# Two group-normalised image self-attention blocks with decomposed relative position bias

A Trainium2 kernel in Tile, and a series of changes to it. Each change is traced through the code, then its result is given.

The kernel runs two attention layers over four images, six head pairs per image and eight query blocks per pair, as one loop of `units` under `tc.manual_schedule(engines=ENGINES)`, which keeps each engine's work in written order. PE forms the products with shared partial sums. VectorE drains most PSUM results, takes the row minimum of the negated scores and transposes; ScalarE does the exponentials and most scaling; Pool builds biases and operand differences. Work for later pairs, the previous image's output projection and the next image's loads are interleaved, partly through the queues `early`, `later`, `at_start`, `at_sums` and `at_stats`. These half-rows (`xn`, `attn`, `os3`, `ox`, `oy`, `or`, `res`, streams and table parts) share tag `u` with `UNITS` slots. Tile's dependencies and slot releases order the engines against each other.

## The inputs

The reference program's inputs, by name, type and shape:

~~~text
x: float32 [4, 32, 32, 768]
L0_conv_Wqkv: float32 [768, 2304]
L0_conv_Wproj: float32 [768, 768]
L0_conv_bproj: float32 [768]
L0_conv_rel_pos_h: float32 [63, 64]
L0_conv_rel_pos_w: float32 [63, 64]
L1_conv_qkv_w: float32 [2304, 768]
L1_conv_qkv_b: float32 [2304]
L1_conv_proj_w: float32 [768, 768]
L1_conv_proj_b: float32 [768]
L1_conv_rel_pos_h: float32 [27, 64]
L1_conv_rel_pos_w: float32 [27, 64]
~~~

## The kernel

This version passes the check below.

~~~python
from contextlib import ExitStack
import concourse.bass as bass
import concourse.tile as tile
from concourse import mybir
from concourse._compat import with_exitstack
FP = mybir.dt.float32
AF = mybir.ActivationFunctionType
ALU = mybir.AluOpType
ENGINES = {getattr(mybir.EngineType, e) for e in ("PE", "DVE", "Activation", "Pool", "SP")}
P = 128
B, HW, C = 4, 32, 768
S = HW * HW
NH, D = 12, 64
NC = C // P
NT = S // P
NG, GS = 32, C // 32
EPS = 1e-5
SCALE = D ** -0.5
HALF = 512
LAYERS = 2
NP = NH // 2
FULL = 2 * HW - 1
BIG = 3.0e38
NB = NC // 2
WIDE = HW + 4
ROWS = (slice(0, D), slice(D, P))
UNITS = 35
@with_exitstack
def attention_blocks(ctx: ExitStack, tc: tile.TileContext, a: dict, out: bass.AP):
    nc = tc.nc
    PSUM = bass.MemoryType.PSUM
    const = ctx.enter_context(tc.tile_pool(name="const", bufs=1))
    wpool = ctx.enter_context(tc.tile_pool(name="weights", bufs=1))
    wopool = ctx.enter_context(tc.tile_pool(name="wo", bufs=4))
    upool = ctx.enter_context(tc.tile_pool(name="unit", bufs=UNITS))
    qkpool = ctx.enter_context(tc.tile_pool(name="qk", bufs=2))
    vpool = ctx.enter_context(tc.tile_pool(name="v", bufs=3))
    scpool = ctx.enter_context(tc.tile_pool(name="sc", bufs=6))
    tmppool = ctx.enter_context(tc.tile_pool(name="tmp", bufs=1))
    tbpool = ctx.enter_context(tc.tile_pool(name="tb", bufs=2))
    ptpool = ctx.enter_context(tc.tile_pool(name="pt", bufs=2))
    relpool = ctx.enter_context(tc.tile_pool(name="rel", bufs=3))
    spool = ctx.enter_context(tc.tile_pool(name="sums", bufs=NC // 2))
    small = ctx.enter_context(tc.tile_pool(name="small", bufs=4))
    dram = ctx.enter_context(tc.tile_pool(name="scratch", bufs=1, space=bass.MemoryType.DRAM))
    dram4 = ctx.enter_context(tc.tile_pool(name="scratch4", bufs=5, space=bass.MemoryType.DRAM))
    dram2 = ctx.enter_context(tc.tile_pool(name="scratch2", bufs=2, space=bass.MemoryType.DRAM))
    ps_s = ctx.enter_context(tc.tile_pool(name="ps_s", bufs=2, space=PSUM))
    ps_m = ctx.enter_context(tc.tile_pool(name="ps_m", bufs=2, space=PSUM))
    mid = [dram.tile([C, S], FP, tag=f"mid{b}", name=f"mid{b}") for b in range(B)]
    srcs = [[a["x"][b] for b in range(B)], mid]
    dsts = [mid, [out[b] for b in range(B)]]
    images = [(l, b) for l in range(LAYERS) for b in range(B)]
    NI = len(images)
    NPAIR = NI * NP
    def unit(name):
        return upool.tile([P, HALF], FP, tag="u", name=name)
    xn_of = {im: [[None] * NC, [None] * NC] for im in range(NI)}
    w_of, wv_of, wo_of = {}, {}, {}
    def chunk(rows, c):
        return rows.rearrange("(p c) s -> p c s", c=NC)[:, c, :]
    def load_x(im, c, h):
        l, b = images[im]
        xn_of[im][h][c] = unit(f"xn_{im}_{c}_{h}")
        load_half(xn_of[im][h][c], l, b, c, h)
    def load_half(to, l, b, c, h):
        nc.sync.dma_start(out=to, in_=chunk(srcs[l][b], c)[:, h * HALF : (h + 1) * HALF])
    def weights_of(g, name):
        if (g, name) not in w_of:
            n = NC if name in "ac" else NB
            w_of[g, name] = wpool.tile([P, n, P], FP, tag=f"w{name}", name=f"w{name}_{g}")
        return w_of[g, name]
    def load_w(g, name):
        im, pair = divmod(g, NP)
        src = a[f"wqk{images[im][0]}"][pair, "ac".index(name)]
        nc.sync.dma_start(out=weights_of(g, name), in_=src.rearrange("p (c o) -> p c o", c=NC))
    def load_wv(g):
        im, pair = divmod(g, NP)
        w = wpool.tile([P, NC, 2 * P], FP, tag="wv", name=f"wv_{g}")
        wv_of[g] = w, None
        nc.sync.dma_start(
            out=w, in_=a[f"wv{images[im][0]}"][pair // 2].rearrange("p (c o) -> p c o", c=NC)
        )
    def combine(g, stage):
        wa, wc, t1, t2, t4 = (weights_of(g, name) for name in "ac124")
        sub = lambda to, x, y: nc.gpsimd.tensor_tensor(to, x, y, ALU.subtract)
        if stage == 0:
            sub(t1, wc[:, :NB], wa[:, :NB])
            sub(wc[:, :NB], wc[:, NB:], wc[:, :NB])
        else:
            sub(t2, wc[:, NB:], t1)
            sub(t4, wa[:, NB:], t2)
    def combine_values(g, stage):
        w, t2 = wv_of[g]
        sub = lambda to, x, y: nc.gpsimd.tensor_tensor(to, x, y, ALU.subtract)
        w11, w21 = w[:, :NB, :P], w[:, NB:, :P]
        w12, w22 = w[:, :NB, P:], w[:, NB:, P:]
        if stage == 0:
            sub(w11, w12, w11)
            sub(w12, w22, w12)
        else:
            t2 = wpool.tile([P, NB, P], FP, tag="w2", name=f"wv2_{g}")
            wv_of[g] = w, t2
            sub(t2, w22, w11)
            sub(w21, w21, t2)
    same_group = ptpool.tile([P, 2, 4, NT, 2, HW], FP, tag="pt", name="same_group")
    same_group = same_group.rearrange("p n r k h i -> p (n r k h i)")[:, :P]
    nc.gpsimd.memset(same_group, 1.0)
    for sign, base in ((1, 0), (-1, GS // NC - 1)):
        nc.gpsimd.affine_select(
            out=same_group, in_=same_group, pattern=[[-sign * (GS // NC), NG], [0, GS // NC]],
            compare_op=ALU.is_ge, fill=0.0, base=base, channel_multiplier=sign,
        )
    tabs = []
    for l in range(LAYERS):
        tab = const.tile([P, 2, 2 * HW], FP, tag=f"tab{l}", name=f"tab{l}")
        nc.gpsimd.memset(tab, 0.0)
        for i, ax in enumerate("hw"):
            src = a[f"rel{ax}{l}"]
            n = src.shape[1]
            nc.scalar.dma_start(out=tab[:, i, FULL - n : FULL], in_=src)
            if n < FULL:
                nc.scalar.copy(
                    tab[:, i, : FULL - n],
                    tab[:, i, FULL - n : FULL - n + 1].to_broadcast([P, FULL - n]),
                )
        nc.scalar.mul(tab, tab, 1.0 / SCALE)
        tabs.append(tab.rearrange("p a r -> p (a r)"))
    for c in range(NC):
        for h in range(2):
            load_x(0, c, h)
    for name in "ac":
        load_w(0, name)
    load_wv(0)
    bo = []
    for l in range(LAYERS):
        t = const.tile([P, NC], FP, tag=f"bo{l}", name=f"bo{l}")
        nc.sync.dma_start(out=t, in_=a[f"bo{l}"])
        bo.append(t)
    bqkv = const.tile([P, 3, NP], FP, tag="bqkv", name="bqkv")
    nc.sync.dma_start(out=bqkv, in_=a["bqkv1"].rearrange("p (k n) -> p k n", k=3))
    means = const.tile([P, NI, 2], FP, tag="means", name="means")
    half_stats = {}
    def stats(im, c, i, x):
        if im not in half_stats:
            half_stats[im] = small.tile([P, 2 * NC, 6], FP, tag="st", bufs=2, name=f"st_{im}"), set()
        st, done = half_stats[im]
        nc.vector.bn_stats(st[:, 2 * c + i, :], x)
        done.add((c, i))
        if len(done) == 2 * NC:
            nc.vector.bn_aggr(means[:, im, :], st.rearrange("p n s -> p (n s)"))
    def norm_first():
        for c in range(NC):
            for i in range(2):
                stats(0, c, i, xn_of[0][i][c])
        mean, var = means[:, 0, 0:1], means[:, 0, 1:2]
        work = small.tile([P, NC + 2], FP, tag="nrm", bufs=2, name="nrm_0")
        off, part, inv, shift, root, mid = (work[:, k : k + 1] for k in range(6))
        total = ps_m.tile([P, 2, HALF], FP, tag="m", name="groups_0")[:, :, 0]
        spare = ps_m.tile([P, 2, HALF], FP, tag="m", name="spare_0")
        def busy(x):
            nc.tensor.matmul(spare[:, 0, : x.shape[-1]], lhsT=same_group, rhs=x, start=True, stop=True)
        for c in (NB, NB):
            busy(xn_of[0][1][c])
        nc.tensor.matmul(total[:, 0:1], lhsT=same_group, rhs=mean, start=True, stop=True)
        nc.vector.scalar_tensor_tensor(off, total[:, 0:1], -NC / GS, mean, ALU.mult, ALU.add)
        nc.vector.scalar_tensor_tensor(part, off, off, var, ALU.mult, ALU.add)
        for _ in range(2):
            busy(same_group)
        nc.tensor.matmul(total[:, 1:2], lhsT=same_group, rhs=part, start=True, stop=True)
        for _ in range(4):
            busy(same_group)
        nc.vector.tensor_scalar(mid, total[:, 0:1], NC / GS, None, ALU.mult)
        nc.vector.tensor_scalar(inv, total[:, 1:2], NC / GS, EPS, ALU.mult, ALU.add)
        nc.scalar.activation(root, inv, AF.Sqrt)
        nc.vector.reciprocal(inv, root)
        nc.vector.tensor_scalar(shift, mid, inv, -1.0, ALU.mult, ALU.mult)
        def apply(c, h, scalar):
            x = xn_of[0][h][c]
            if scalar:
                nc.scalar.activation(x, x, AF.Identity, bias=shift, scale=inv)
            else:
                nc.vector.tensor_scalar(x, x, inv, shift, ALU.mult, ALU.add)
        def exponential_table():
            nc.scalar.activation(root, shift, AF.Exp, scale=0.0)
        return apply, exponential_table
    turned = [const.tile([P, HW], FP, tag=f"turned{k}", name=f"turned{k}") for k in range(3)]
    for t in turned:
        nc.gpsimd.memset(t, 0.0)
    def norm(im):
        work = small.tile([P, NC + 2], FP, tag="nrm", bufs=2, name=f"nrm_{im}")
        inv, shift, var = (work[:, k : k + 1] for k in range(3))
        w0, w1, w2 = turned
        n = GS // NC
        by_group = lambda x: x.rearrange("p (g k) -> p g k", k=n)
        def spread(to, x):
            total = work[:, : HW // n]
            nc.vector.tensor_reduce(total, by_group(x), mybir.AxisListType.X, ALU.add)
            nc.vector.tensor_scalar(
                by_group(to), total.unsqueeze(2).to_broadcast([P, HW // n, n]), 1.0 / n, None, ALU.mult
            )
        def group_means():
            nc.vector.tensor_copy(w0[:, :2], means[:, im, :])
            nc.vector.transpose(w1, w0)
            spread(w0, w1)
        def squares():
            nc.gpsimd.tensor_tensor(w1, w1, w0, ALU.subtract)
            nc.gpsimd.tensor_tensor(w1, w1, w1, ALU.mult)
        def group_variances():
            spread(w1, w1)
            nc.vector.transpose(w2, w0)
            nc.vector.transpose(w0, w1)
            nc.vector.tensor_scalar(var, w2[:, 1:2], w0[:, 0:1], EPS, ALU.add, ALU.add)
            nc.scalar.activation(inv, var, AF.Sqrt)
        def inverses():
            nc.vector.reciprocal(inv, inv)
            nc.vector.tensor_scalar(shift, w2[:, 0:1], inv, -1.0, ALU.mult, ALU.mult)
        def apply(c, h):
            x = xn_of[im][h][c]
            nc.scalar.activation(x, x, AF.Identity, bias=shift, scale=inv)
        return {6: group_means, 7: group_variances, 0: inverses}, squares, apply
    sum_tiles = {}
    def sums(im, which, c, engine=nc.gpsimd):
        x0, x1 = xn_of[im]
        if which != 1:
            sum_tiles[im, which, c] = spool.tile(
                [P, HALF], FP, tag=f"s{which}", name=f"s{which}_{im}_{c}"
            )
        s = lambda k: sum_tiles[im, k, c]
        to, x, y = {
            1: lambda: (x1[c], x1[c], x1[c + NB]),
            2: lambda: (s(2), x1[c], x0[c]),
            3: lambda: (s(3), x0[c], x1[c]),
            4: lambda: (s(4), x0[c + NB], s(2)),
        }[which]()
        engine.tensor_tensor(to, x, y, ALU.add if which == 1 else ALU.subtract)
    qk_of, v_of, rel_of, t_of = {}, {}, {}, {}
    class Crossed:
        def __init__(self, make):
            self.make, self.parts = make, None
        def part(self):
            self.parts = self.parts or self.make()
            self.last = next(self.parts, None)
        def between(self, scalar=False):
            x = self.last[:, 0:1]
            if scalar:
                nc.scalar.copy(x, x)
                return
            nc.vector.tensor_reduce(x, x, mybir.AxisListType.X, ALU.max)
    def crossed(t, pairs, two, kept=1):
        n = len(pairs)
        for half in range(2):
            for at in range(n):
                at = n - 1 - at if half else at
                for h in range(2):
                    h = h ^ half
                    to, w, x = two(t, pairs[at], h, ROWS[h ^ half])
                    nc.tensor.matmul(
                        to, lhsT=w, rhs=x, start=at == half == 0, stop=at == 0 and half == 1
                    )
            if half == 0:
                yield two(t, pairs[n - 1], 1, slice(0, P))[kept]
    def products(g, kind):
        im, pair = divmod(g, NP)
        wa, wc, t1, t2, t4 = (weights_of(g, name) for name in "ac124")
        x0, x1 = xn_of[im]
        s2, s3, s4 = ([sum_tiles.get((im, k, c)) for c in range(NB)] for k in (2, 3, 4))
        bias = images[im][0] > 0
        if kind == 0:
            for which, tag in enumerate("qk"):
                qk_of[g, which] = qkpool.tile([P, S], FP, tag=tag, name=f"{tag}_{g}")
        q, k = qk_of[g, 0], qk_of[g, 1]
        t = ps_m.tile([P, 2, HALF], FP, tag="m", name=f"pj_{g}_{kind}")
        ops = {
            0: ((wa, x0), (wa[:, NB:], x0[NB:])),
            1: ((t2, s2), (wc, s3)),
            2: ((t1, x1), (t4, x1[NB:])),
            3: ((wc[:, NB:], s4),),
        }[kind]
        if kind == 3:
            w, x = ops[0]
            for c in range(NB):
                for h, rows in enumerate(ROWS):
                    nc.tensor.matmul(
                        t[:, h, :], lhsT=w[rows, c, :], rhs=x[c][rows, :],
                        start=(c == 0), stop=(c == NB - 1),
                    )
        else:
            yield from crossed(t, range(NB), lambda t, c, h, rows: (
                t[:, h, :], ops[h][0][rows, c, :], ops[h][1][c][rows, :]
            ))
        qs = [q[:, :HALF], q[:, HALF:]]
        ks = [k.rearrange("p (a m) -> p a m", a=4)[:, :, i * P : (i + 1) * P] for i in range(2)]
        ts = [t[:, h, :] for h in range(2)]
        turned = lambda x: x.rearrange("p (m a) -> p a m", a=4)
        kept = qs[1].rearrange("p (a m) -> p a m", a=4)
        def add(to, x, y, which=None):
            if which is None or not bias:
                nc.vector.tensor_tensor(to, x, y, ALU.add)
            else:
                nc.vector.scalar_tensor_tensor(
                    to, x, bqkv[:, which, pair : pair + 1], y, ALU.add, ALU.add
                )
        ts = [turned(x) for x in ts]
        if kind == 0:
            nc.scalar.copy(kept, ts[0])
            add(turned(qs[0]), ts[1], kept, 0)
            early_positions.append(lambda: positions(g, 0))
        elif kind == 1:
            add(ks[0], ts[0], kept)
            add(ks[1], ts[1], ks[0])
        elif kind == 2:
            add(turned(qs[1]), ts[1], ks[1], 0)
            add(ks[0], ts[0], ks[0])
            add(ks[1], ts[0], ks[1], 1)
        else:
            add(ks[0], ts[0], ks[0], 1)
            add(ks[0], ts[1], ks[0])
            if g + 1 < NPAIR:
                later.append(lambda: load_w(g + 1, "c"))
    def values(g, kind):
        im = g // NP
        w, w2 = wv_of[g]
        x0, x1 = xn_of[im]
        s2, s3, s4 = ([sum_tiles.get((im, k, c)) for c in range(NB)] for k in (2, 3, 4))
        if kind in (0, 3):
            v_of[g + kind // 3] = vpool.tile([P, NT, P], FP, tag="v", name=f"v_{g + kind // 3}")
        w11, w21 = w[:, :NB, :P], w[:, NB:, :P]
        w12, w22 = w[:, :NB, P:], w[:, NB:, P:]
        blocks = range(4)
        t = ps_m.tile([P, 2, 4, P], FP, tag="m", name=f"pv_{g}_{kind}")
        if kind == 3:
            for b in blocks:
                for c in range(NB):
                    for h, rows in enumerate(ROWS):
                        nc.tensor.matmul(
                            t[:, h, b, :], lhsT=s4[c][rows, b * P : (b + 1) * P], rhs=w22[rows, c, :],
                            start=(b, c) == (0, 0), stop=(b, c) == (3, NB - 1),
                        )
        else:
            ops = {
                0: ((w11, x0), (w21, x0[NB:])),
                1: ((w2, s2), (w12, s3)),
                2: ((w11, x1), (w21, x1[NB:])),
            }[kind]
            yield from crossed(t, [(b, c) for b in blocks for c in range(NB)], lambda t, bc, h, rows: (
                t[:, h, bc[0], :], ops[h][1][bc[1]][rows, bc[0] * P : (bc[0] + 1) * P],
                ops[h][0][rows, bc[1], :],
            ), 2)
        y00, y10 = v_of[g][:, :4], v_of[g][:, 4:]
        if kind:
            y01, y11 = v_of[g + 1][:, :4], v_of[g + 1][:, 4:]
        ts = [t[:, h] for h in range(2)]
        add = lambda to, x, y: nc.vector.tensor_tensor(to, x, y, ALU.add)
        if kind == 0:
            nc.scalar.copy(y10, ts[0])
            add(y00, ts[1], y10)
        elif kind == 3:
            add(y01, ts[0], y10)
            add(y01, ts[1], y01)
        elif kind == 1:
            add(y11, ts[0], y10)
            add(y01, ts[0], y01)
            add(y11, ts[1], y11)
        else:
            add(y10, ts[1], y11)
            add(y01, ts[0], y01)
            add(y11, ts[0], y11)
            if g + 2 < NPAIR:
                later.append(lambda: load_wv(g + 2))
    def positions(g, i):
        l = images[g // NP][0]
        q = qk_of[g, 0]
        if i == 0:
            t_of[g] = dram2.tile([2 * P, HALF], FP, tag="tdr", name=f"tdr_{g}")
        ps = ps_m.tile([P, 2, 4, P], FP, tag="m", name=f"tp_{g}_{i}")
        for j in range(4):
            for h in range(2):
                rows = slice(h * D, (h + 1) * D)
                at = 4 * i + j
                nc.tensor.matmul(
                    ps[:, h, j, :], lhsT=q[rows, at * P : (at + 1) * P], rhs=tabs[l][rows, :],
                    start=True, stop=True,
                )
        t = tmppool.tile([P, 2 * HW, 2, 4], FP, tag="tmp", name=f"t_{g}_{i}")
        nc.scalar.copy(t, ps[:, :, :, 2 * HW :].rearrange("p h j r -> p r h j"))
        raw = tmppool.tile([P, 2, 4, WIDE], FP, tag="raw", name=f"raw_{g}_{i}")
        first = ps[:, :, 0, 2 * HW - WIDE - 4 * 4 * i : 2 * HW - 4 * 4 * i]
        nc.scalar.copy(
            raw, bass.AP(first.tensor, first.offset, [first.ap[0], first.ap[1], [P - 4, 4], [1, WIDE]])
        )
        return lambda: place_positions(g, i, t, raw)
    def place_positions(g, i, t, raw):
        nc.scalar.dma_start(
            out=t_of[g][i * P : (i + 1) * P, :], in_=t.rearrange("p r h j -> p (r h j)")
        )
        both = relpool.tile([P, 2, 2, 4, HW], FP, tag="rel", name=f"rel_{g}_{i}")
        rel, turned = both[:, 0], both[:, 1].rearrange("p h j r -> p (h j r)")
        rel_of[g, i] = rel, turned
        for y in range(4):
            rows = slice(y * HW, (y + 1) * HW)
            nc.scalar.copy(rel[rows], raw[rows, :, :, WIDE - 1 - HW - y : WIDE - 1 - y])
        later.append(lambda: diagonals(g, i))
    def diagonals(g, i):
        td = t_of[g]
        for y in range(4):
            src = bass.AP(
                td.tensor, td.offset + (i * P + HW * y) * HALF + (HW - 1) * 8,
                [[HALF - 8, HW], [1, 8 * HW]],
            )
            (nc.scalar if y % 2 and not g + i else nc.sync).dma_start(
                out=rel_of[g, i][1][y * HW : (y + 1) * HW], in_=src
            )
    sc_of, st_of, tb_of, pt_of, attn_of = {}, {}, {}, {}, {}
    def biases(g, n):
        (rel, turned), m = rel_of[g, n // 4], n % 4
        turned = turned.rearrange("p (l a h j) -> p h j a l", a=4, h=2, j=4)
        for h in range(2):
            sc = scpool.tile([P, HW, HW], FP, tag="sc", name=f"sc_{g}_{n}_{h}")
            sc_of[g, n, h] = sc
            shape = [P, 4, HW, 8]
            nc.gpsimd.tensor_tensor(
                sc.rearrange("p (a k) (u l) -> p a (k u) l", a=4, l=8),
                rel[:, h, m, :].unsqueeze(1).unsqueeze(3).to_broadcast(shape),
                turned[:, h, m].unsqueeze(2).to_broadcast(shape),
                ALU.add,
            )
    def scores(g, n):
        q, k = qk_of[g, 0], qk_of[g, 1]
        ps = [ps_s.tile([P, S], FP, tag="s", name=f"s_{g}_{n}_{h}") for h in range(2)]
        for i in range(2):
            cols = slice(i * HALF, (i + 1) * HALF)
            for h in range(2):
                rows = slice(h * D, (h + 1) * D)
                nc.tensor.matmul(
                    ps[h][:, cols], lhsT=q[rows, n * P : (n + 1) * P], rhs=k[rows, cols],
                    start=True, stop=True,
                )
        return lambda: exponentials(g, n, ps)
    def exponentials(g, n, ps):
        scale = SCALE if g // NP < B else SCALE * SCALE
        st = small.tile([P, 3, 2], FP, tag="sm", name=f"sm_{g}_{n}")
        st_of[g, n] = st
        for h in range(2):
            sc = sc_of[g, n, h].rearrange("p k j -> p (k j)")
            nc.vector.tensor_tensor_reduce(
                out=sc, in0=ps[h], in1=sc, scale=-scale, scalar=BIG, op0=ALU.add, op1=ALU.min,
                accum_out=st[:, 0, h : h + 1],
            )
            nc.scalar.activation(
                sc, sc, AF.Exp, bias=st[:, 0, h : h + 1], scale=-1.0,
                accum_out=st[:, 1, h : h + 1],
            )
    def divide(g, n):
        st = st_of[g, n]
        nc.vector.reciprocal(st[:, 2, :], st[:, 1, :])
        for h in range(2):
            sc = sc_of[g, n, h].rearrange("p k j -> p (k j)")
            nc.scalar.mul(sc, sc, st[:, 2, h : h + 1])
    def turn(g, n):
        tb = tbpool.tile([P, HW, 2, HW], FP, tag="tb", name=f"tb_{g}_{n}")
        for h in range(2):
            nc.vector.transpose(tb[:, :, h, :], sc_of[g, n, h])
        td = dram4.tile([P, S * 2], FP, tag="td", name=f"td_{g}_{n}")
        nc.sync.dma_start(out=td, in_=tb.rearrange("p k h i -> p (k h i)"))
        behind[(2, 1, 1, 0)[n % 4]].append(lambda queue=None: read_back(g, n, td, queue))
    def read_back(g, n, td, queue=None):
        quarter, u = divmod(n, 2)
        if u == 0:
            pt_of[g, quarter] = ptpool.tile(
                [P, 2, 4, NT, 2, HW], FP, tag="pt", name=f"pt_{g}_{quarter}"
            )
        (queue or nc.sync).dma_start(
            out=pt_of[g, quarter][:, u].rearrange("p r k h i -> p r (k h i)"),
            in_=td.rearrange("(r j) (a t) -> (j a) r t", r=4, a=4),
        )
    def weigh(g, quarters):
        if quarters[0] % 2 == 0:
            attn_of.setdefault(g, []).append(unit(f"attn_{g}_{quarters[0] // 2}"))
        n = len(quarters)
        av = ps_m.tile([P, S], FP, tag="m", name=f"av_{g}_{quarters[0]}")[:, : n * 2 * P]
        for at, quarter in enumerate(quarters):
            for k in range(NT):
                for h in range(2):
                    rows = slice(h * D, (h + 1) * D)
                    nc.tensor.matmul(
                        av[rows, at * 2 * P : (at + 1) * 2 * P], lhsT=v_of[g][:, k, rows],
                        rhs=pt_of[g, quarter].rearrange("p n r k h i -> p (n r) k h i")[:, :, k, h, :],
                        start=(k == 0), stop=(k == NT - 1),
                    )
        at = quarters[0] % 2 * 2 * P
        to = attn_of[g][quarters[0] // 2][:, at : at + n * 2 * P]
        im, pair = divmod(g, NP)
        if images[im][0] == 0:
            nc.vector.tensor_copy(to, av)
        else:
            nc.vector.tensor_scalar(to, av, bqkv[:, 2, pair : pair + 1], None, ALU.add)
    CUTS = [0, NC // 2, NC - 1, NC]
    LAST = NI - 1
    tables = {}
    def combined(l, o, stage, held={}):
        if stage == 0:
            tables[l, o] = dram.tile([4, P, NB * P], FP, tag=f"tw{l}_{o}", name=f"tw_{l}_{o}")
            held[l, o] = [unit(f"t{k}_{l}_{o}")[:, : NB * P] for k in range(4)]
            for k, t in enumerate(held[l, o]):
                nc.sync.dma_start(
                    out=t, in_=a[f"wo{l}"][o + k % 2 * NB][:, k // 2 * NB * P : (k // 2 + 1) * NB * P]
                )
            return
        b11, b12, b21, b22 = held[l, o]
        sub = lambda to, x, y: nc.gpsimd.tensor_tensor(to, x, y, ALU.subtract)
        if stage == 1:
            sub(b11, b12, b11)
            sub(b12, b22, b12)
        elif stage == 2:
            sub(b22, b22, b11)
            sub(b21, b21, b22)
        else:
            for k, t in enumerate((b11, b22, b12, b21)):
                nc.sync.dma_start(out=tables[l, o][k], in_=t)
    def single(l, o, which):
        if (l, o) not in tables:
            tables[l, o] = dram.tile([4, P, NB * P], FP, tag=f"tw{l}_{o}", name=f"tw_{l}_{o}")
        raw = lambda k: a[f"wo{l}"][o + k % 2 * NB][:, k // 2 * NB * P : (k // 2 + 1) * NB * P]
        made = lambda k: tables[l, o][k - 1]
        x, y = (unit(f"t{k}_{l}_{o}_{which}")[:, : NB * P] for k in range(2))
        for to, at in zip((x, y), {
            1: lambda: (raw(1), raw(0)), 2: lambda: (raw(3), made(1)),
            4: lambda: (raw(2), made(2)), 3: lambda: (raw(3), raw(1)),
        }[which]()):
            nc.sync.dma_start(out=to, in_=at)
        at_sums.setdefault(here[0] + 2, []).append(
            lambda: nc.gpsimd.tensor_tensor(x, x, y, ALU.subtract)
        )
        at_start.setdefault(here[0] + 3, []).append(
            lambda: nc.sync.dma_start(out=made(which), in_=x)
        )
    order = [
        (im, kind, o) for im in range(LAST)
        for kind, o in ("a0", "a1", "a2", "b0", "b1", "b2", "c0", "c1", "d0", "c2", "d1", "d2")
    ]
    order = [(im, kind, int(o)) for im, kind, o in order]
    order_of = {group: at for at, group in enumerate(order)}
    out_weights = {}
    def fetch_out(at):
        if at >= len(order):
            if at < len(order) + 2:
                fetch(3 + 4 * (at - len(order)))
            return
        im, kind, o = order[at]
        l = images[im][0]
        raw = lambda k: a[f"wo{l}"][o + k % 2 * NB][:, k // 2 * NB * P : (k // 2 + 1) * NB * P]
        made = lambda k: tables[l, o][k - 1]
        out_weights[im, kind, o] = []
        for k, src in enumerate({
            "a": lambda: (raw(0), made(3)), "b": lambda: (raw(2), made(2)),
            "c": lambda: (made(1), made(4)), "d": lambda: (raw(3),),
        }[kind]()):
            w = wopool.tile([P, NB, P], FP, tag="wo", name=f"wo_{im}_{kind}{o}_{k}")
            nc.sync.dma_start(out=w, in_=src.rearrange("p (c o) -> p c o", o=P))
            out_weights[im, kind, o].append(w)
    s3_of, kept_x, kept_y = {}, {}, {}
    def out_sums(im, which, c):
        part = lambda k, i: attn_of[im * NP + k * NB + c][i]
        if which == 3:
            s3_of[im, c] = unit(f"os3_{im}_{c}")
        to, x, y, op = {
            3: lambda: (s3_of[im, c], part(0, 0), part(0, 1), ALU.subtract),
            1: lambda: (part(0, 1), part(0, 1), part(1, 1), ALU.add),
            2: lambda: (part(0, 0), part(0, 1), part(0, 0), ALU.subtract),
            4: lambda: (part(1, 0), part(1, 0), part(0, 0), ALU.subtract),
        }[which]()
        nc.gpsimd.tensor_tensor(to, x, y, op)
    def out_product(im, kind, o):
        l = images[im][0]
        ws = out_weights[im, kind, o]
        half = lambda p, i: [attn_of[im * NP + p * NB + c][i] for c in range(NB)]
        t = ps_m.tile([P, 2, HALF], FP, tag="m", name=f"o{kind}_{im}_{o}")
        if kind == "d":
            for c in range(NB):
                for h, rows in enumerate(ROWS):
                    nc.tensor.matmul(
                        t[:, h, :], lhsT=ws[0][rows, c, :], rhs=half(1, 0)[c][rows],
                        start=(c == 0), stop=(c == NB - 1),
                    )
        else:
            xs = {
                "a": lambda: (half(0, 0), [s3_of[im, c] for c in range(NB)]),
                "b": lambda: (half(1, 0), half(0, 0)),
                "c": lambda: (half(0, 1), half(1, 1)),
            }[kind]()
            yield from crossed(t, range(NB), lambda t, c, h, rows: (
                t[:, h, :], ws[h][rows, c, :], xs[h][c][rows]
            ))
        t0, t1 = t[:, 0, :], t[:, 1, :]
        add = lambda to, x, y: nc.vector.tensor_tensor(to, x, y, ALU.add)
        def with_bias(to, x, y, o):
            nc.vector.scalar_tensor_tensor(to, x, bo[l][:, o : o + 1], y, ALU.add, ALU.add)
        if kind == "a":
            kept_x[o], kept_y[o] = unit(f"ox_{im}_{o}"), unit(f"oy_{im}_{o}")
            nc.vector.tensor_copy(kept_x[o], t0)
            add(kept_y[o], t1, kept_x[o])
        elif kind == "b":
            x, y, r = kept_x[o], kept_y[o], unit(f"or_{im}_{o}_0")
            with_bias(r, t0, x, o)
            add(x, t1, x)
            add(y, t1, y)
            complete(im, o, 0, r, 4 if o == 2 else 1)
        elif kind == "c":
            x, y, r = kept_x[o], kept_y[o], unit(f"or_{im}_{o}_1")
            add(x, t0, x)
            with_bias(r, t1, y, o)
            with_bias(y, t0, y, o + NB)
            complete(im, o, 1, r, 14 if o == 2 else 1)
            complete(im, o + NB, 1, y, 14 if o == 2 else 2)
        else:
            x = kept_x[o]
            with_bias(x, t0, x, o + NB)
            add(x, t1, x)
            complete(im, o + NB, 0, x, (3, 6, 14)[o])
        at = order_of[im, kind, o]
        ahead_by = {"d0": (2, 3), "c2": (3,), "d1": (), "d2": (2,)}
        for k in ahead_by.get(f"{kind}{o}", (2,)):
            early.append(lambda k=k: fetch_out(at + k))
    def complete(im, o, i, r, delay):
        l, b = images[im]
        if im + 1 == LAST and delay > 4:
            delay = 2
        def load():
            res = unit(f"res_{im}_{o}_{i}")
            load_half(res, l, b, o, i)
            at_sums.setdefault(here[0] + 1, []).append(lambda: add(res))
        def add(res):
            nc.gpsimd.tensor_tensor(res, res, r, ALU.add)
            at_start.setdefault(here[0] + 1, []).append(lambda: store(res))
        def store(res):
            nc.sync.dma_start(out=chunk(dsts[l][b], o)[:, i * HALF : (i + 1) * HALF], in_=res)
            if l + 1 < LAYERS:
                at_stats.setdefault(here[0], []).append(lambda: stats(im + B, o, i, res))
        at_start.setdefault(here[0] + delay, []).append(load)
    at_start, at_sums, at_stats, here = {}, {}, {}, [0]
    parts = [(o, i) for o in range(NC) for i in range(2)]
    res_of, sum_of = {}, {}
    fetched = [0, 0]
    def fetch(upto):
        l, b = images[LAST]
        while fetched[0] <= min(upto, len(parts) - 1):
            o, i = parts[fetched[0]]
            if i == 0:
                w = wopool.tile([P, NB, P], FP, tag="wo", name=f"wo_{LAST}_{o}")
                nc.sync.dma_start(
                    out=w, in_=a[f"wo{l}"][o][:, : NB * P].rearrange("p (c o) -> p c o", o=P)
                )
                for c in range(NB):
                    wo_of[LAST, o, c] = w[:, c, :]
            res_of[o, i] = unit(f"res_{LAST}_{o}_{i}")
            load_half(res_of[o, i], l, b, o, i)
            fetched[0] += 1
    def fetch_last():
        l = images[NI - 1][0]
        src = a[f"wo{l}"].rearrange("o p (c k) -> c p o k", c=NC)
        for c in range(NC // 2, NC):
            if c + 1 < NC:
                w = weights_of(NPAIR, "ac"[c - NC // 2])
            else:
                w = wpool.tile([P, NC, 2 * P], FP, tag="wv", name=f"w_last_{c}")[:, :, :P]
            nc.sync.dma_start(out=w, in_=src[c])
            for o in range(NC):
                wo_of[NI - 1, o, c] = w[:, o, :]
    def project_out_two(o):
        t = ps_m.tile([P, 2, HALF], FP, tag="m", name=f"oo_{o}")
        yield from crossed(t, range(NB), lambda t, c, i, rows: (
            t[:, i, :], wo_of[LAST, o, c][rows], attn_of[LAST * NP + c][i][rows],
        ))
        for i in range(2):
            put_result(0, o, i, t[:, i, :])
    def project_out(p, o, i):
        c0, c1 = CUTS[p : p + 2]
        t = ps_m.tile([P, S], FP, tag="m", name=f"o_{p}_{o}_{i}")[:, :HALF]
        for c in range(c0, c1):
            nc.tensor.matmul(
                t, lhsT=wo_of[LAST, o, c], rhs=attn_of[LAST * NP + c][i],
                start=(c == c0), stop=(c == c1 - 1),
            )
            if c < c1 - 1:
                yield True
        put_result(p, o, i, t)
        yield True
    def put_result(p, o, i, t):
        l, b = images[LAST]
        if p == 0:
            sum_of[o, i] = to = res_of[o, i]
            nc.vector.scalar_tensor_tensor(to, t, bo[l][:, o : o + 1], to, ALU.add, ALU.add)
        else:
            to = sum_of[o, i]
            nc.vector.tensor_tensor(to, t, to, ALU.add)
        if p == 2:
            nc.sync.dma_start(out=chunk(dsts[l][b], o)[:, i * HALF : (i + 1) * HALF], in_=to)
        if p == 0 and i == 1:
            fetch(2 * o + 9)
    early, later, early_positions = [], [], []
    behind = [[], [], [], []]
    def run(todo):
        while todo:
            todo.pop(0)()
    def prepare(g):
        first, kinds = (g - 1, (1, 2)) if g % 2 else (g, (0, 3))
        groups = {f"G{kind}": Crossed(lambda kind=kind: products(g, kind)) for kind in range(4)}
        for k, kind in enumerate(kinds):
            groups[f"V{k}"] = Crossed(lambda kind=kind: values(first, kind))
        return groups
    out_plan = {
        0: ("b0", "b1", None), 1: ("b2", "c0", None), 2: ("c1", "", "d0"), 3: ("c2", "d1", "d2"),
        4: ("a0", "", ""), 5: ("a1", "a2", None),
    }
    def out_groups(g):
        im, pair = divmod(g, NP)
        plan = out_plan[pair]
        if im == LAST and pair >= 4:
            make = [lambda o=o: project_out_two(o) for o in range(2)] if pair == 4 else [None, None]
        else:
            at = im if pair >= 4 else im - 1
            if at < 0:
                return {}
            make = [
                (lambda name=name: out_product(at, name[0], int(name[1]))) if name else None
                for name in plan if name is not None
            ]
        groups = [make_one and Crossed(make_one) for make_one in make]
        if len(groups) == 2:
            groups.append(groups[1])
        return dict(zip(("O0", "O1", "O next"), groups))
    def put_out(p, groups):
        return [(project_out(p, at // 2, at % 2), CUTS[p + 1] - CUTS[p]) for at in groups]
    def take(groups, n):
        while groups and n > 0:
            group, count = groups[0]
            if next(group, None) is None:
                groups.pop(0)
            else:
                groups[0] = (group, count - 1)
                n -= 1
        while groups and groups[0][1] == 0:
            for _ in groups.pop(0)[0]:
                pass
    streams = [(0, n) for n in range(6)] + [(1, 3), (1, 4), (2, 4), (2, 5), (3, 2), (3, 3)]
    loads = {
        (3, 5): ((0, 0),), (3, 6): ((0, 3),), (4, 0): ((0, 1), (0, 4)), (4, 1): ((1, 0), (1, 1), (0, 2)),
        (4, 2): ((1, 3), (1, 4), (0, 5)), (4, 3): ((1, 2), (1, 5)),
    }
    streams = {at: divmod(k, 2) for k, at in enumerate(streams)}
    out_sum_steps = {
        (4, 1): (0, 3, 0), (4, 2): (0, 3, 1), (4, 3): (0, 3, 2), (5, 2): (0, 1, 0), (5, 4): (0, 1, 1),
        (0, 3): (1, 1, 2), (0, 1): (1, 2, 0), (0, 2): (1, 2, 1), (0, 4): (1, 2, 2),
    }
    combining = {}
    for k in range(NB):
        for stage, after in enumerate((0, 2, 3, 4)):
            combining.setdefault(NT + 2 + 10 * k + after, []).append((0, k, stage))
    singles = [(0, 3), (1, 3), (2, 3), (0, 1), (0, 2), (0, 4), (1, 1), (1, 2), (2, 1), (2, 2), (1, 4), (2, 4)]
    singles = {
        ((3 + k // 6) * NP + p) * NT + n: made
        for k, (made, (p, n)) in enumerate(zip(singles, 2 * [(0, 1), (0, 4), (1, 2), (2, 4), (3, 2), (4, 0)]))
    }
    applies = {
        1: ((0, 0), (0, 3)), 2: ((0, 1), (0, 4)), 3: ((1, 0), (1, 1), (0, 2)),
        4: ((1, 3), (1, 4), (0, 5)), 5: ((1, 2), (1, 5)),
    }
    sum_steps = {
        (4, 4): ((3, 0), (3, 1)),
        (4, 5): ((1, 0), (2, 0), (4, 0)),
        (4, 6): ((1, 1), (2, 1), (4, 1)),
        (4, 7): ((3, 2), (1, 2)),
        (5, 0): ((2, 2),),
        (5, 1): ((4, 2),),
    }
    with tc.manual_schedule(engines=ENGINES):
        apply, exponential_table = norm_first()
        for stage in range(2):
            combine(0, stage)
        for h in range(2):
            for c in range(NB):
                apply(c, h, False)
                apply(c + NB, h, True)
        exponential_table()
        for c in range(NB):
            sums(0, 3, c, nc.vector)
        for which in (1, 4):
            for c in range(NB):
                if which == 4:
                    sums(0, 2, c, nc.vector)
                sums(0, which, c)
        now = prepare(0)
        def both(*names):
            for name in names:
                now[name].part()
            for name in names:
                now[name].between(scalar="G0" in names)
            for name in names:
                now[name].part()
        both("G0", "V0")
        placing = [early_positions.pop()()]
        run(placing)
        both("G1", "G2")
        later.pop(0)()
        for stage in range(2):
            combine_values(0, stage)
        load_w(1, "a")
        now["G3"].part()
        positions(0, 1)()
        run(later)
        run(later)
        ahead = prepare(1)
        biases(0, 0)
        scores(0, 0)()
        ahead["G0"].part()
        ahead["G0"].between()
        divide(0, 0)
        biases(0, 1)
        held = []
        same = {
            0: ("O1 previous", "G0", "V0"), 4: ("G1", "G3", "G2"), 5: ("G2", "O0"),
            7: ("O0", "O1", "G0 next"),
        }
        plans = {**same, 1: ("V0", "V1"), 3: ("V1", "G1")}, {**same, 1: ("V0",), 3: ("G1", "V1")}
        first_plan = {
            **same, 0: ("G0", "V3"), 1: ("V0",), 2: ("V0", "V1"), 3: ("V1", "G1"),
        }
        before = {"V3": now["V1"]}
        units = [(g, n) for g in range(NPAIR) for n in range(NT)]
        for at, (g, n) in enumerate(units):
            im, pair = divmod(g, NP)
            end = im == LAST
            here[0] = at
            if n == 0:
                now = dict(ahead) if g + 1 < NPAIR else {}
                ahead = prepare(g + 2) if g + 2 < NPAIR else {}
                if g + 1 < NPAIR:
                    now.update(out_groups(g))
                now["O1 previous"], now["V3"] = before.get("O next"), before.get("V3")
                now["G0 next"] = ahead.get("G0")
                before = now
                if pair == 3 and not end:
                    stages, squares, apply = norm(im + 1)
                todo = []
                if g + 1 == NPAIR:
                    fetch_last()
                    todo = put_out(0, range(4, 12)) + put_out(1, range(12))
                    todo += put_out(2, range(0, 12, 2))
            shares = [3, 6, 0, 6, 6, 6, 0, 6]
            if not end:
                for h, c in loads.get((pair, n), ()):
                    load_x(im + 1, c, h)
            if (pair, n) in streams and im + 1 < B:
                c, i = streams[pair, n]
                x = unit(f"stream_{im + 1}_{c}_{i}")
                load_half(x, 0, im + 1, c, i)
                at_stats.setdefault(at + 2, []).append(
                    lambda im=im, c=c, i=i, x=x: stats(im + 1, c, i, x)
                )
            for part in combining.get(at, []):
                if part[2] % 3 == 0:
                    combined(*part)
            if at in singles:
                made = singles[at]
                at_start.setdefault(at, []).append(lambda made=made: single(LAYERS - 1, *made))
            if (pair, n) == (4, 0) and im == 0:
                fetch_out(0)
                fetch_out(1)
            if n == 3 and 0 < g + 1 < NPAIR - 1:
                later.append(lambda: load_w(g + 2, "a"))
            if n not in (2, 6) or at == 2:
                for group in held:
                    group.between()
                held = []
            run(at_start.pop(at, []))
            run(early)
            early, later = later, early
            if at + 2 < len(units):
                biases(*units[at + 2])
            if pair == 2 and n < NB and im:
                out_sums(im - 1, 4, n)
            exps = scores(*units[at + 1]) if at + 1 < len(units) else None
            if n == 7:
                placing = []
            if n == 7 and g + 1 < NPAIR:
                placing.append(positions(g + 1, 1))
            if exps:
                exps()
            if n in (2, 7):
                run(placing)
            run(behind[0])
            behind.append(behind.pop(0))
            if (pair, n) in ((3, 7), (4, 0)) and not end:
                stages[n]()
            pieces = [now[name] for name in (plans[pair % 2] if g else first_plan).get(n, ()) if now.get(name)]
            if n == 0 and len(pieces) == 2:
                pieces.insert(0, None)
            def run_part(k):
                if k < len(pieces) and pieces[k]:
                    group = pieces[k]
                    started = group.parts is not None
                    group.part()
                    if not started and group.last is not None:
                        held.append(group)
            run_part(0)
            turn(g, n)
            done = 2 if n == 0 else len(pieces) if n == 1 or (n, pair % 2) == (3, 0) else 1
            for k in range(1, done):
                run_part(k)
            if n == 1:
                placing = [positions_of() for positions_of in early_positions]
                early_positions.clear()
            if (n, pair % 2) == (3, 0):
                for group in held:
                    group.between(scalar=True)
                held = []
            if at + 1 < len(units):
                divide(*units[at + 1])
            if n in (0, 1) and g + 1 < NPAIR:
                combine(g + 1, n)
            if n in (3, 5) and pair % 2 and g + 1 < NPAIR:
                combine_values(g + 1, n // 4)
            if pair == 4 and not end:
                for h, c in applies.get(n, ()):
                    apply(c, h)
            if not end:
                for which, c in sum_steps.get((pair, n), ()):
                    sums(im + 1, which, c)
            if (pair, n) in out_sum_steps:
                back, which, c = out_sum_steps[pair, n]
                if 0 <= im - back < LAST:
                    out_sums(im - back, which, c)
            for part in combining.get(at, []):
                if part[2] % 3:
                    combined(*part)
            run(at_sums.pop(at, []))
            run(at_stats.pop(at, []))
            if (pair, n) == (3, 6) and not end:
                stages[n]()
                squares()
            if (n, pair % 2) == (3, 1):
                for group in held:
                    group.between()
                held = []
            for k in range(done, len(pieces)):
                run_part(k)
            take(todo, shares[n])
            if n == 6:
                weigh(g, (0, 1))
            elif n == 2 and g:
                weigh(g - 1, (2, 3))
        for reads in behind:
            for read in reads:
                read(nc.scalar)
        take(todo, 24)
        for quarter in (2, 3):
            weigh(NPAIR - 1, (quarter,))
        todo = put_out(2, range(1, 12, 2))
        take(todo, len(todo))
def kernel(
    x, L0_conv_Wqkv, L0_conv_Wproj, L0_conv_bproj, L0_conv_rel_pos_h, L0_conv_rel_pos_w,
    L1_conv_qkv_w, L1_conv_qkv_b, L1_conv_proj_w, L1_conv_proj_b, L1_conv_rel_pos_h,
    L1_conv_rel_pos_w,
):
    import concourse.bacc as bacc
    import numpy as np
    from concourse.bass_utils import run_bass_kernel_spmd
    def by_pair(w):
        w = w.reshape(P, NC, 3, NP, P)[:, :, :2]
        return w.transpose(3, 2, 0, 1, 4).reshape(NP, 2, P, NC * P)
    def by_two(w):
        w = w[:, 2 * C :].reshape(P, NC, NP // 2, 2 * P)
        return w.transpose(2, 0, 1, 3).reshape(NP // 2, P, NC * 2 * P)
    def by_output(w):
        return w.reshape(NC, P, P, NC).transpose(3, 1, 0, 2).reshape(NC, P, NC * P)
    def table(r):
        r = np.asarray(r)[::-1].T
        return np.concatenate([r, r], axis=0)
    arrays = {
        "x": np.asarray(x).reshape(B, S, C).transpose(0, 2, 1),
        "wqk0": by_pair(np.asarray(L0_conv_Wqkv)),
        "wqk1": by_pair(np.asarray(L1_conv_qkv_w).T),
        "wv0": by_two(np.asarray(L0_conv_Wqkv)),
        "wv1": by_two(np.asarray(L1_conv_qkv_w).T),
        "wo0": by_output(np.asarray(L0_conv_Wproj)),
        "wo1": by_output(np.asarray(L1_conv_proj_w).T),
        "bqkv1": np.asarray(L1_conv_qkv_b).reshape(3 * NP, P).T,
        "bo0": np.asarray(L0_conv_bproj).reshape(P, NC),
        "bo1": np.asarray(L1_conv_proj_b).reshape(P, NC),
        "relh0": table(L0_conv_rel_pos_h),
        "relw0": table(L0_conv_rel_pos_w),
        "relh1": table(L1_conv_rel_pos_h),
        "relw1": table(L1_conv_rel_pos_w),
    }
    arrays = {n: np.ascontiguousarray(v) for n, v in arrays.items()}
    nc = bacc.Bacc("TRN2", target_bir_lowering=False, num_devices=1, dynamic_dma_scratch_size=1024)
    aps = {n: nc.dram_tensor(f"in_{n}", v.shape, FP, kind="ExternalInput").ap() for n, v in arrays.items()}
    out = nc.dram_tensor("out", (B, C, S), FP, kind="ExternalOutput").ap()
    with tile.TileContext(nc) as tc:
        attention_blocks(tc, aps, out)
    r = run_bass_kernel_spmd(nc, [{f"in_{n}": v for n, v in arrays.items()}], core_ids=[0])
    got = r.results[0]["out"]
    return np.ascontiguousarray(got.transpose(0, 2, 1)).reshape(B, HW, HW, C)
~~~

## The check

Each version is built for the chip and then run in the instruction-level simulator with its race detector on. The run must end, and the outputs must be finite and agree with the reference within bounds. A version can fail by a data race (a PSUM bank conflict among them), a semaphore race, a deadlock, NaN or inf, wrong values, a read of memory that it has not written, or a refusal by the build. The simulator fills memory that was never written with NaN and refuses most reads of bytes that still belong to an earlier tile. Tile gives a tile its slot at its first write; tiles of one tag take their slots in the order in which the code first writes them, while other ready work may be reordered; a deadlock over slots is found when the kernel is built.

## Change 1, to the kernel above

~~~diff
--- before.py
+++ after.py
@@ -519,7 +519,7 @@
             for k, t in enumerate((b11, b22, b12, b21)):
                 nc.sync.dma_start(out=tables[l, o][k], in_=t)
     def single(l, o, which):
-        if (l, o) not in tables:
+        if which == 1:
             tables[l, o] = dram.tile([4, P, NB * P], FP, tag=f"tw{l}_{o}", name=f"tw_{l}_{o}")
         raw = lambda k: a[f"wo{l}"][o + k % 2 * NB][:, k // 2 * NB * P : (k // 2 + 1) * NB * P]
         made = lambda k: tables[l, o][k - 1]
@@ -757,11 +757,8 @@
     for k in range(NB):
         for stage, after in enumerate((0, 2, 3, 4)):
             combining.setdefault(NT + 2 + 10 * k + after, []).append((0, k, stage))
-    singles = [(0, 3), (1, 3), (2, 3), (0, 1), (0, 2), (0, 4), (1, 1), (1, 2), (2, 1), (2, 2), (1, 4), (2, 4)]
-    singles = {
-        ((3 + k // 6) * NP + p) * NT + n: made
-        for k, (made, (p, n)) in enumerate(zip(singles, 2 * [(0, 1), (0, 4), (1, 2), (2, 4), (3, 2), (4, 0)]))
-    }
+    singles = [(o, which) for o in range(NB) for which in (1, 2, 4, 3)]
+    singles = {3 * NP * NT + 5 * k: single for k, single in enumerate(singles)}
     applies = {
         1: ((0, 0), (0, 3)), 2: ((0, 1), (0, 4)), 3: ((1, 0), (1, 1), (0, 2)),
         4: ((1, 3), (1, 4), (0, 5)), 5: ((1, 2), (1, 5)),
~~~

The change runs the twelve `single` steps output by output in the order 1, 2, 4, 3, one every five units from the fourth image, and allocates `tables[l, o]` when `which == 1`. Two things are to be checked: whether each `made(...)` is stored before `single` or `fetch_out` reads it, and whether tag `u` has slots for both tiles of each step at its new unit.

The twelve calls of `single` fall at units 144 + 5k, and each stores `made(which)` three units after its loads. So `made(1)` is stored two units before `which` 2 reads it, and `made(2)` two units before `which` 4. The last store is at unit 202, while `c2` of image 3, finishing at unit 223, is what queues the first `fetch_out` of layer 1. The first place holds.

The call with k = 3 falls at unit 159, pair 19, n = 7. Tag `u` then holds 12 `xn`, 12 `attn` of image 2, 3 `attn` of pairs 18 and 19, 6 `ox`/`oy` and the two new tiles: 35. `run_part(0)` finishes `b2` there, and `with_bias(r, t0, x, o)` on VectorE writes `r`, the 36th.

`turn(19, 7)` stands behind that write. The six `sc` slots hold units (19, 7), (20, 0) and (20, 1), so Pool's `biases(20, 2)` waits for the turn. The subtract that would release a `single` tile is at (20, 1), behind those biases. Every other holder is last read in pair 20 or after, so the circle is closed.

Verdict: it deadlocks.

Result: the version deadlocked.

~~~text
DeadlockException: Deadlock detected!
Tile sc_20_2_0_11247 (needed by I-11248, InstTensorTensor from kernel.py::422) is waiting for a slot of tag 'sc' of pool 'sc' (bufs=6); all of that tag's slots are held by sc_19_7_0_11060, sc_19_7_1_11062, sc_20_0_0_11104, sc_20_0_1_11106, sc_20_1_0_11167, sc_20_1_1_11169.
[cut]
~~~

## Change 2, to the kernel above

~~~diff
--- before.py
+++ after.py
@@ -453,10 +453,14 @@
             )
     def divide(g, n):
         st = st_of[g, n]
+        last = g + 1 == NPAIR
         nc.vector.reciprocal(st[:, 2, :], st[:, 1, :])
         for h in range(2):
             sc = sc_of[g, n, h].rearrange("p k j -> p (k j)")
-            nc.scalar.mul(sc, sc, st[:, 2, h : h + 1])
+            if h == 0 and n in (2, 4) and not last:
+                nc.gpsimd.tensor_scalar(sc, sc, st[:, 2, h : h + 1], 1.0, ALU.mult, ALU.mult)
+            else:
+                nc.scalar.mul(sc, sc, st[:, 2, h : h + 1])
     def turn(g, n):
         tb = tbpool.tile([P, HW, 2, HW], FP, tag="tb", name=f"tb_{g}_{n}")
         for h in range(2):
@@ -518,23 +522,6 @@
         else:
             for k, t in enumerate((b11, b22, b12, b21)):
                 nc.sync.dma_start(out=tables[l, o][k], in_=t)
-    def single(l, o, which):
-        if (l, o) not in tables:
-            tables[l, o] = dram.tile([4, P, NB * P], FP, tag=f"tw{l}_{o}", name=f"tw_{l}_{o}")
-        raw = lambda k: a[f"wo{l}"][o + k % 2 * NB][:, k // 2 * NB * P : (k // 2 + 1) * NB * P]
-        made = lambda k: tables[l, o][k - 1]
-        x, y = (unit(f"t{k}_{l}_{o}_{which}")[:, : NB * P] for k in range(2))
-        for to, at in zip((x, y), {
-            1: lambda: (raw(1), raw(0)), 2: lambda: (raw(3), made(1)),
-            4: lambda: (raw(2), made(2)), 3: lambda: (raw(3), raw(1)),
-        }[which]()):
-            nc.sync.dma_start(out=to, in_=at)
-        at_sums.setdefault(here[0] + 2, []).append(
-            lambda: nc.gpsimd.tensor_tensor(x, x, y, ALU.subtract)
-        )
-        at_start.setdefault(here[0] + 3, []).append(
-            lambda: nc.sync.dma_start(out=made(which), in_=x)
-        )
     order = [
         (im, kind, o) for im in range(LAST)
         for kind, o in ("a0", "a1", "a2", "b0", "b1", "b2", "c0", "c1", "d0", "c2", "d1", "d2")
@@ -544,8 +531,8 @@
     out_weights = {}
     def fetch_out(at):
         if at >= len(order):
-            if at < len(order) + 2:
-                fetch(3 + 4 * (at - len(order)))
+            if at == len(order):
+                fetch(3)
             return
         im, kind, o = order[at]
         l = images[im][0]
@@ -697,7 +684,7 @@
         if p == 2:
             nc.sync.dma_start(out=chunk(dsts[l][b], o)[:, i * HALF : (i + 1) * HALF], in_=to)
         if p == 0 and i == 1:
-            fetch(2 * o + 9)
+            fetch(2 * o + 5)
     early, later, early_positions = [], [], []
     behind = [[], [], [], []]
     def run(todo):
@@ -743,25 +730,17 @@
         while groups and groups[0][1] == 0:
             for _ in groups.pop(0)[0]:
                 pass
-    streams = [(0, n) for n in range(6)] + [(1, 3), (1, 4), (2, 4), (2, 5), (3, 2), (3, 3)]
-    loads = {
-        (3, 5): ((0, 0),), (3, 6): ((0, 3),), (4, 0): ((0, 1), (0, 4)), (4, 1): ((1, 0), (1, 1), (0, 2)),
-        (4, 2): ((1, 3), (1, 4), (0, 5)), (4, 3): ((1, 2), (1, 5)),
-    }
+    streams = [(p, n) for p in range(3) for n in (1, 3, 5)] + [(3, n) for n in (0, 2, 4)]
     streams = {at: divmod(k, 2) for k, at in enumerate(streams)}
     out_sum_steps = {
-        (4, 1): (0, 3, 0), (4, 2): (0, 3, 1), (4, 3): (0, 3, 2), (5, 2): (0, 1, 0), (5, 4): (0, 1, 1),
+        (4, 0): (0, 3, 0), (4, 1): (0, 3, 1), (4, 2): (0, 3, 2), (5, 2): (0, 1, 0), (5, 4): (0, 1, 1),
         (0, 3): (1, 1, 2), (0, 1): (1, 2, 0), (0, 2): (1, 2, 1), (0, 4): (1, 2, 2),
+        (2, 1): (1, 4, 0), (2, 2): (1, 4, 1), (2, 3): (1, 4, 2),
     }
     combining = {}
-    for k in range(NB):
-        for stage, after in enumerate((0, 2, 3, 4)):
-            combining.setdefault(NT + 2 + 10 * k + after, []).append((0, k, stage))
-    singles = [(0, 3), (1, 3), (2, 3), (0, 1), (0, 2), (0, 4), (1, 1), (1, 2), (2, 1), (2, 2), (1, 4), (2, 4)]
-    singles = {
-        ((3 + k // 6) * NP + p) * NT + n: made
-        for k, (made, (p, n)) in enumerate(zip(singles, 2 * [(0, 1), (0, 4), (1, 2), (2, 4), (3, 2), (4, 0)]))
-    }
+    for k in range(LAYERS * NB):
+        for stage in range(4):
+            combining.setdefault(NT + 4 * k + stage + (stage > 0), []).append((k // NB, k % NB, stage))
     applies = {
         1: ((0, 0), (0, 3)), 2: ((0, 1), (0, 4)), 3: ((1, 0), (1, 1), (0, 2)),
         4: ((1, 3), (1, 4), (0, 5)), 5: ((1, 2), (1, 5)),
@@ -848,9 +827,9 @@
                     todo = put_out(0, range(4, 12)) + put_out(1, range(12))
                     todo += put_out(2, range(0, 12, 2))
             shares = [3, 6, 0, 6, 6, 6, 0, 6]
-            if not end:
-                for h, c in loads.get((pair, n), ()):
-                    load_x(im + 1, c, h)
+            if pair == 4 and n < 3 and not end:
+                for c in range(NC) if n == 0 else range(3 * n - 3, 3 * n):
+                    load_x(im + 1, c, n > 0)
             if (pair, n) in streams and im + 1 < B:
                 c, i = streams[pair, n]
                 x = unit(f"stream_{im + 1}_{c}_{i}")
@@ -861,9 +840,6 @@
             for part in combining.get(at, []):
                 if part[2] % 3 == 0:
                     combined(*part)
-            if at in singles:
-                made = singles[at]
-                at_start.setdefault(at, []).append(lambda made=made: single(LAYERS - 1, *made))
             if (pair, n) == (4, 0) and im == 0:
                 fetch_out(0)
                 fetch_out(1)
@@ -878,8 +854,6 @@
             early, later = later, early
             if at + 2 < len(units):
                 biases(*units[at + 2])
-            if pair == 2 and n < NB and im:
-                out_sums(im - 1, 4, n)
             exps = scores(*units[at + 1]) if at + 1 < len(units) else None
             if n == 7:
                 placing = []
~~~

The change moves some `divide` multiplies to `nc.gpsimd`, replaces `single` with `combined` for both layers, and reschedules streams, `load_x`, `out_sums` and `fetch`. Two things are to be checked: whether all twelve `stats` calls of a streamed image precede `group_means` at `(3, 6)`, and whether the `load_x` and `os3` tiles requested from `(4, 0)` get `u` slots whose release does not depend on later work.

`streams` has twelve entries, the last at `(3, 4)`. Its `stats` is filed for `at + 2`, so `run(at_stats.pop(at, []))` issues it at `(3, 6)`, ahead of `stages[n]()`. At `(4, 0)` of the first image `u` holds 12 `xn`, 7 `attn`, 4 `combined` tiles, 6 loads and 1 `os3`: 30.

Pair 8, n = 1 starts with 35 tiles: 12 `xn`, 12 `attn` of image 0, 3 of pairs 6 and 7, 6 `ox`/`oy`, and the `or` tiles of `b2` and `c0`. The stream load takes the slot `out_sums(0, 4, 0)` frees. The `res` load of `c0` needs another, and its wait holds `nc.sync`, whose work `tc.manual_schedule` keeps in written order.

Behind it on `nc.sync` are the DMAs of `diagonals(8, 1)`. Pool opens n = 2 with `biases(8, 4)`, which reads their result; `out_sums(0, 4, 1)`, the next release, follows on Pool. The stream's `stats` at n = 3 stands behind an `attn` write later in tag order than this `res`, and the `or` of `b2` is added at n = 4. Nothing can move.

Verdict: it deadlocks.

Result: the version deadlocked.

~~~text
DeadlockException: Deadlock detected!
Tile res_0_0_1_4760 (needed by I-4761, InstDMACopy from kernel.py::67) is waiting for a slot of tag 'u' of pool 'unit' (bufs=35); all of that tag's slots are held by attn_0_1_1112, attn_1_0_1351, attn_1_1_1650, attn_2_0_1886, attn_2_1_2164, attn_3_0_2408, attn_3_1_2743, attn_4_0_2985, attn_4_1_3262, attn_5_0_3486, attn_5_1_3806, attn_6_0_4035, attn_6_1_4338, attn_7_0_4569, or_0_0_1_4710, or_0_2_0_4648, ox_0_0_3064, ox_0_1_3565, ox_0_2_3626, oy_0_0_3065, oy_0_1_3566, oy_0_2_3627, stream_2_3_0_4757, xn_1_0_False_2508, xn_1_0_True_2598, xn_1_1_False_2510, xn_1_1_True_2600, xn_1_2_False_2512, xn_1 [cut]
If the tiles on a line above must be live at the same time, raise bufs= for their tag or give some of them another tag.
  line 974, in kernel: with tile.TileContext(nc) as tc:
~~~

## Change 3, to the kernel above

~~~diff
--- before.py
+++ after.py
@@ -453,10 +453,14 @@
             )
     def divide(g, n):
         st = st_of[g, n]
+        last = g + 1 == NPAIR
         nc.vector.reciprocal(st[:, 2, :], st[:, 1, :])
         for h in range(2):
             sc = sc_of[g, n, h].rearrange("p k j -> p (k j)")
-            nc.scalar.mul(sc, sc, st[:, 2, h : h + 1])
+            if h == 0 and n in (2, 4) and not last:
+                nc.gpsimd.tensor_scalar(sc, sc, st[:, 2, h : h + 1], 1.0, ALU.mult, ALU.mult)
+            else:
+                nc.scalar.mul(sc, sc, st[:, 2, h : h + 1])
     def turn(g, n):
         tb = tbpool.tile([P, HW, 2, HW], FP, tag="tb", name=f"tb_{g}_{n}")
         for h in range(2):
@@ -518,23 +522,6 @@
         else:
             for k, t in enumerate((b11, b22, b12, b21)):
                 nc.sync.dma_start(out=tables[l, o][k], in_=t)
-    def single(l, o, which):
-        if (l, o) not in tables:
-            tables[l, o] = dram.tile([4, P, NB * P], FP, tag=f"tw{l}_{o}", name=f"tw_{l}_{o}")
-        raw = lambda k: a[f"wo{l}"][o + k % 2 * NB][:, k // 2 * NB * P : (k // 2 + 1) * NB * P]
-        made = lambda k: tables[l, o][k - 1]
-        x, y = (unit(f"t{k}_{l}_{o}_{which}")[:, : NB * P] for k in range(2))
-        for to, at in zip((x, y), {
-            1: lambda: (raw(1), raw(0)), 2: lambda: (raw(3), made(1)),
-            4: lambda: (raw(2), made(2)), 3: lambda: (raw(3), raw(1)),
-        }[which]()):
-            nc.sync.dma_start(out=to, in_=at)
-        at_sums.setdefault(here[0] + 2, []).append(
-            lambda: nc.gpsimd.tensor_tensor(x, x, y, ALU.subtract)
-        )
-        at_start.setdefault(here[0] + 3, []).append(
-            lambda: nc.sync.dma_start(out=made(which), in_=x)
-        )
     order = [
         (im, kind, o) for im in range(LAST)
         for kind, o in ("a0", "a1", "a2", "b0", "b1", "b2", "c0", "c1", "d0", "c2", "d1", "d2")
@@ -544,8 +531,8 @@
     out_weights = {}
     def fetch_out(at):
         if at >= len(order):
-            if at < len(order) + 2:
-                fetch(3 + 4 * (at - len(order)))
+            if at == len(order):
+                fetch(3)
             return
         im, kind, o = order[at]
         l = images[im][0]
@@ -637,7 +624,7 @@
             nc.sync.dma_start(out=chunk(dsts[l][b], o)[:, i * HALF : (i + 1) * HALF], in_=res)
             if l + 1 < LAYERS:
                 at_stats.setdefault(here[0], []).append(lambda: stats(im + B, o, i, res))
-        at_start.setdefault(here[0] + delay, []).append(load)
+        at_start.setdefault(here[0] + 1, []).append(load)
     at_start, at_sums, at_stats, here = {}, {}, {}, [0]
     parts = [(o, i) for o in range(NC) for i in range(2)]
     res_of, sum_of = {}, {}
@@ -697,7 +684,7 @@
         if p == 2:
             nc.sync.dma_start(out=chunk(dsts[l][b], o)[:, i * HALF : (i + 1) * HALF], in_=to)
         if p == 0 and i == 1:
-            fetch(2 * o + 9)
+            fetch(2 * o + 5)
     early, later, early_positions = [], [], []
     behind = [[], [], [], []]
     def run(todo):
@@ -710,7 +697,7 @@
             groups[f"V{k}"] = Crossed(lambda kind=kind: values(first, kind))
         return groups
     out_plan = {
-        0: ("b0", "b1", None), 1: ("b2", "c0", None), 2: ("c1", "", "d0"), 3: ("c2", "d1", "d2"),
+        0: ("b0", "b1", None), 1: ("b2", "c0", None), 2: ("c1", "d0", "d1"), 3: ("c2", "d2", ""),
         4: ("a0", "", ""), 5: ("a1", "a2", None),
     }
     def out_groups(g):
@@ -754,14 +741,9 @@
         (0, 3): (1, 1, 2), (0, 1): (1, 2, 0), (0, 2): (1, 2, 1), (0, 4): (1, 2, 2),
     }
     combining = {}
-    for k in range(NB):
-        for stage, after in enumerate((0, 2, 3, 4)):
-            combining.setdefault(NT + 2 + 10 * k + after, []).append((0, k, stage))
-    singles = [(0, 3), (1, 3), (2, 3), (0, 1), (0, 2), (0, 4), (1, 1), (1, 2), (2, 1), (2, 2), (1, 4), (2, 4)]
-    singles = {
-        ((3 + k // 6) * NP + p) * NT + n: made
-        for k, (made, (p, n)) in enumerate(zip(singles, 2 * [(0, 1), (0, 4), (1, 2), (2, 4), (3, 2), (4, 0)]))
-    }
+    for k in range(LAYERS * NB):
+        for stage in range(4):
+            combining.setdefault(NT + 4 * k + stage + (stage > 0), []).append((k // NB, k % NB, stage))
     applies = {
         1: ((0, 0), (0, 3)), 2: ((0, 1), (0, 4)), 3: ((1, 0), (1, 1), (0, 2)),
         4: ((1, 3), (1, 4), (0, 5)), 5: ((1, 2), (1, 5)),
@@ -861,9 +843,6 @@
             for part in combining.get(at, []):
                 if part[2] % 3 == 0:
                     combined(*part)
-            if at in singles:
-                made = singles[at]
-                at_start.setdefault(at, []).append(lambda made=made: single(LAYERS - 1, *made))
             if (pair, n) == (4, 0) and im == 0:
                 fetch_out(0)
                 fetch_out(1)
~~~

The change moves some `divide` multiplies to `nc.gpsimd`, builds both layers' tables with `combined`, issues every `complete` load one unit after its product, and reorders the `d` products in `out_plan`. Two things are to be checked: whether `fetch_out` fills `out_weights` for `d1` and `d2` before `out_product` reads them, and whether tag `u` has slots for the `combined` and `res` tiles at their new times.

`d0` is index 8 in `order` and runs at `(2, 7)`, appending `fetch_out` for indices 10 and 11 to `early`. At `(3, 0)` `run(early)` precedes the part that starts `d1`, and `d2` runs at `(3, 7)`. With the two tiles of `c2` these fill the 4 `wo` slots: `c1` and `d0` gave up three at `(2, 7)`, and the fourth was already free. Both entries exist when read.

`combined` spans units 8 to 32 of the first image; at unit 28 there are 12 `xn`, 6 `attn`, 2 streams and at most 8 of its tiles, 28 in all.

In later images `(2, 1)` opens with 12 `xn`, 11 old and 3 new `attn`, 6 `ox`/`oy`, 2 `or` and 1 `res`: 35. Two `res` loads follow; Pool frees two slots in that unit, by `out_sums(im - 1, 4, n)` and by the add for `b2`, and neither needs a DMA issued behind those loads. At `(3, 0)` three `res` loads again make 35, and the load for `d1` at `(3, 1)` takes a slot from Pool's three adds there, whose inputs are already loaded.

Verdict: it passes the check.

Result: the version passed the check.
